# A change to a kernel

A Trainium2 kernel in Tile for eight cores. Each change is traced through the code before it is run; then its result is given, and at the end why.

## The inputs

From the reference program:

~~~python
kernel_name = 'mk_xattn_seq_d2_seqx_r4_47969e'
~~~

The reference program's inputs, by name, type and shape, before any split over the cores:

~~~text
x: bfloat16 [8, 256, 320]
ctx_768: bfloat16 [8, 77, 192]
L0_xattn_Wq: bfloat16 [320, 320]
L0_xattn_Wk: bfloat16 [192, 320]
L0_xattn_Wv: bfloat16 [192, 320]
L0_xattn_Wq_ca: bfloat16 [4, 320]
L0_xattn_Wk_ca: bfloat16 [192, 320]
L0_xattn_Wv_ca: bfloat16 [192, 320]
L0_xattn_Wout: bfloat16 [320, 320]
L0_xattn_b_out: bfloat16 [320]
L1_xattn_Wq: bfloat16 [320, 320]
L1_xattn_Wk: bfloat16 [192, 320]
L1_xattn_Wv: bfloat16 [192, 320]
L1_xattn_Wo: bfloat16 [320, 320]
L1_xattn_bo: bfloat16 [320]
~~~

## The kernel

This version passes the check below. Parts that the changes do not touch are left out, as marked.

~~~python
import math
import ml_dtypes
import numpy as np
from concourse import masks, mybir
from concourse.engine_type import EngineType
from concourse.libnrt import PhysicalAddress, get_dma_mask_from_physical, logical_to_physical_core_id
BF = mybir.dt.bfloat16
F32 = mybir.dt.float32
U32 = mybir.dt.uint32
# ... lines 10 to 16 stand in the diff
C_M8, C_SEL, C_MROW, C_S4, C_RS, C_W = 0, 24, 29, 30, 34, 290
def _consts():
    c = np.zeros((128, C_W), np.float32)
    p = np.arange(128)
    for k in range(3):
        for h in range(8):
            c[:, C_M8 + 8 * k + h] = ((128 * k + p) // 40 == h) & (128 * k + p < 320)
    for r in range(5):
        c[:, C_SEL + r] = p % 32 == r
    c[:, C_MROW] = p % 32 == 8
    for g in range(4):
        c[32 * g + 4, C_S4 + g] = 1.0
    for j in range(2):
        for g in range(4):
            for t in range(4):
                c[73 + t, C_RS + 128 * j + 32 * g + 4 * j + t] = 1.0
    idx = np.linspace(0, 191, 256).astype(np.int64)
    e = np.zeros((128, 2, 256), np.float32)
    for q in range(256):
        e[idx[q] % 128, idx[q] // 128, q] = 1.0
    return c.astype(ml_dtypes.bfloat16), e.astype(ml_dtypes.bfloat16)
def kernel(tc, ins, outs):
    nc = tc.nc
    out = outs[0]
    PE, ACT, DVE, POOL, SP = nc.tensor, nc.scalar, nc.vector, nc.gpsimd, nc.sync
    cnp, enp = _consts()
    cdram = nc.inline_tensor(cnp, name="kconst")
# ... lines 44 to 50 stand in the diff
            return sb.tile(shape, dt, name=name)
        def tM(name, shape):
            return pM.tile(shape, F32, name=name, tag="M")
        def tA(name, shape):
            return pA.tile(shape, F32, name=name, tag="A")
        def tT(name, shape):
            return pT.tile(shape, BF, name=name, tag="T")
        xq = S([128, 2, 384], "xq")
        ctxn = S([77, 192], "ctxn")
        cst = S([128, C_W], "cst")
        idt = S([128, 128], "idt")
        ex = S([128, 2, 256], "ex")
        wqca = S([4, 384], "wqca")
        wq, wout = S([128, 3, 384], "wq"), S([128, 3, 384], "wout")
# ... lines 65 to 67 left out
        wkca, wvca = S([96, 2, 384], "wkca"), S([96, 2, 384], "wvca")
        w2 = S([33, 384], "w2")
        bo33 = S([33, 320], "bo33")
        warm = S([128, 256], "warm")
        DVE.memset(warm[:], 0.0)
        DVE.memset(xq[:, :, 320:384], 0.0)
        DVE.memset(wqca[:, 320:384], 0.0)
        masks.make_identity(nc, idt[:])
        def zero(eng, ap):
            eng.memset(ap.bitcast(U32), 0)
        zero(POOL, wq[64:128, 2, 0:320])
        zero(POOL, wq[:, :, 320:384])
        POOL.memset(wkca[:, :, 320:384], 0.0)
        zero(POOL, wout[64:128, 2, 0:320])
        POOL.memset(wout[:, :, 320:384], 0.0)
        POOL.memset(wvca[:, :, 320:384], 0.0)
        POOL.memset(w2[32:33, 320:384], 0.0)
# ... lines 85 to 92 stand in the diff
            def ld320(eng, t, name):
                eng.dma_start(out=t[:, 0:2, 0:320], in_=ins[name][0:256, :].rearrange("(c p) d -> p c d", p=128))
                eng.dma_start(out=t[0:64, 2, 0:320], in_=ins[name][256:320, :])
            def ld192(eng, t, name):
                eng.dma_start(out=t[:, :, 0:320], in_=ins[name].rearrange("(c p) d -> p c d", p=96))
            ld320(SP, wq, "L0_xattn_Wq")
            ld192(SP, wk, "L0_xattn_Wk")
            ld192(SP, wkca, "L0_xattn_Wk_ca")
            ld192(SP, wv, "L0_xattn_Wv")
            ld320(SP, wout, "L0_xattn_Wout")
            ld192(SP, wvca, "L0_xattn_Wv_ca")
            SP.dma_start(out=w2[32:33, 0:320], in_=ins["L0_xattn_b_out"][:].unsqueeze(0))
            SP.dma_start(out=ex[:], in_=edram[:, :, :])
            ld192(SP, wk1, "L1_xattn_Wk")
            ld320(SP, wq1, "L1_xattn_Wq")
            ld192(SP, wv1, "L1_xattn_Wv")
# ... lines 109 to 115 stand in the diff
        v0x = S([73, 8, 41], "v0x")
        g2blk = S([128, 3, 8, 32], "g2blk")
        xg = S([128, 2, 8, 33], "xg")
        wk1p = S([96, 2, 20, 32], "wk1p")
        wq1p = S([128, 3, 20, 32], "wq1p")
        v1x = S([77, 20, 17], "v1x")
        m1pad = S([128, 2, 128], "m1pad")
        hsn = S([128, 2, 384], "hsn")
        on = S([128, 2, 384], "on")
        p2t = S([33, 256], "p2t")
        k1m = S([128, 4, 77], "k1m")
        every = S([128, 2, 7, 320], "every")
        xt = S([128, 3, 256], "xt")
        u = S([128, 256], "u")
        ca1a = S([128, 2, 192], "ca1a")
        ctxt = S([96, 2, 77], "ctxt")
        wqt = S([128, 3, 320], "wqt")
        g2s = S([128, 3, 32], "g2s")
        k0p = S([128, 4, 73], "k0p")
        k1p = S([128, 5, 77], "k1p")
        q0t = S([128, 2, 4, 128], "q0t")
        ca2A, ca2B = S([128, 2, 128], "ca2A"), S([128, 2, 64], "ca2B")
        ecA, ecB = S([128, 4, 2, 2, 128], "ecA"), S([128, 4, 2, 2, 64], "ecB")
        mt0, mt1 = S([128, 2, 128], "mt0"), S([128, 2, 128], "mt1")
        e0 = S([73, 2, 2, 4, 128], "e0")
        hst = S([128, 3, 2, 128], "hst")
        x1t = S([128, 3, 2, 128], "x1t")
        q1t = S([128, 2, 5, 128], "q1t")
        e1 = S([77, 2, 4, 5, 128], "e1")
        ot = S([128, 3, 2, 128], "ot")
        fin = S([128, 2, 320], "fin")
# ... lines 147 to 152 stand in the diff
        zero(POOL, m0pad[:])
# ... lines 154 to 166 stand in the diff
                    out=wqcablk[:, c, :].rearrange("p (g w) -> p g w", g=4)[:, :, 0:8].rearrange("p g (j t) -> p g j t", j=2),
                    in0=T["pwc"][:, c, :].unsqueeze(1).unsqueeze(1).to_broadcast([128, 4, 2, 4]),
                    in1=cst[:, C_M8 + 8 * c:C_M8 + 8 * c + 8].rearrange("p (g j) -> p g j", j=2).unsqueeze(3).to_broadcast([128, 4, 2, 4]),
                    op=OP.mult)
        def ptw(co):
            if co == 0:
                T["ptw"] = tT("ptw", [128, 3, 320])
            for ci in range(3):
                n = 128 if ci < 2 else 64
                PE.transpose(T["ptw"][:, co, 128 * ci:128 * ci + n], wq[0:n, ci, 128 * co:128 * co + 128], idt[0:n, 0:n])
        def pc1():
            T["pc1"] = [tM("pc1", [128, 2, 256]) for _ in range(4)]
            for j in range(2):
                for g in range(4):
                    PE.matmul(T["pc1"][g][:, j, :], lhsT=ca1a[32 * g:32 * g + 32, j, 0:128], rhs=u[32 * g:32 * g + 32, :],
                              start=True, stop=True, tile_position=(32 * g, 0))
        def redA(g):
            DVE.tensor_reduce(out=mpad[:, 0:2, 32 * g + 8], in_=T["pc1"][g][:], axis=AX.X, op=OP.max, negate=True)
        def pc1b(g):
            T["pc1b", g] = tM("pc1b", [128, 256])
            for j in range(2):
# ... lines 188 to 208 stand in the diff
                              rhs=ca[32 * g:32 * g + 32, :, :], start=True, stop=True, tile_position=(32 * g, 0))
# ... lines 210 to 230 stand in the diff
                for k in range(2):
                    PE.matmul(T["pk0"][:, c, :], lhsT=wkp[:, k, 2 * c:2 * c + 2, :], rhs=ctxt[:, k, 0:73], start=k == 0, stop=k == 1)
        def pq0(t, cs):
            if cs[0] == 0:
                T["pq0", t] = tA("pq0", [128, 4, 128])
# ... lines 236 to 251 stand in the diff
                    out=g2blk[0:r, c, h0:h0 + n, :],
                    in0=g2s[0:r, c, :].unsqueeze(1).to_broadcast([r, n, 32]),
                    in1=cst[0:r, C_M8 + 8 * c + h0:C_M8 + 8 * c + h0 + n].unsqueeze(2).to_broadcast([r, n, 32]),
                    op=OP.mult)
        def pxg(kt):
            T["pxg", kt] = tA("pxg", [128, 8, 32])
            for c in range(3):
                PE.matmul(T["pxg", kt][:], lhsT=xt[:, c, 128 * kt:128 * kt + 128], rhs=g2blk[:, c], start=c == 0, stop=c == 2)
        def pv0():
            T["pv0"] = tA("pv0", [73, 320])
            for k in range(2):
                PE.matmul(T["pv0"][:], lhsT=ctxt[:, k, 0:73], rhs=wv[:, k, :], start=k == 0, stop=k == 1)
        def ps0(t):
            T["ps0", t] = [tM("ps0", [128, 4, 73]) for _ in range(2)]
            for c in range(4):
                for j in range(2):
                    PE.matmul(T["ps0", t][j][:, c, :], lhsT=q0t[64 * j:64 * j + 64, t, c, :], rhs=k0p[64 * j:64 * j + 64, c, :],
                              start=True, stop=True, tile_position=(64 * j, 0))
        def red0(t, j):
            DVE.tensor_reduce(out=m0pad[:, t, 32 * j:32 * j + 4], in_=T["ps0", t][j][:], axis=AX.X, op=OP.max, negate=True)
        def mT(pad, t):
            T["mt"] = tT("ptm", [128, 128])
            PE.transpose(T["mt"][:], pad[:, t, :], idt[:])
        def mTc(dst, t):
            DVE.tensor_copy(out=dst[:, t, :], in_=T["mt"][:])
        def pe0(t):
            ps = T["pe0", t] = [tM("pe0", [73, 4, 128]) for _ in range(2)]
            for c in range(4):
                for j in range(2):
                    PE.matmul(ps[j][:, c, :], lhsT=k0p[64 * j:64 * j + 64, c, :], rhs=q0t[64 * j:64 * j + 64, t, c, :],
                              start=c == 0, stop=False, tile_position=(64 * j, 0))
        def pe0m(t):
            ps = T["pe0", t]
            for c in range(4):
                for j in range(2):
                    PE.matmul(ps[j][:, c, :], lhsT=cst[32 * j:32 * j + 32, C_SEL + c:C_SEL + c + 1].to_broadcast([32, 73]),
                              rhs=mt0[32 * j:32 * j + 32, t, :], start=False, stop=c == 3, tile_position=(32 * j, 0))
        def exp0(t, j):
            ACT.activation(out=e0[:, t, j], in_=T["pe0", t][j][:], func=AF.Exp)
        def po0(t):
            po = T["po0", t] = tA("po0", [128, 8, 41])
            for j in range(2):
                for c in range(4):
                    PE.matmul(po[:, 2 * c + j, :], lhsT=e0[:, t, j, c, :], rhs=v0x[:, 2 * c + j, :], start=True, stop=True)
        def nrm0(t):
            r0 = S([128, 8], f"r0_{t}", F32)
            DVE.reciprocal(r0[:], T["po0", t][:, :, 40])
            DVE.tensor_tensor(out=hsn[:, t, 0:320].rearrange("p (h d) -> p h d", h=8), in0=T["po0", t][:, :, 0:40],
                              in1=r0[:].unsqueeze(2).to_broadcast([128, 8, 40]), op=OP.mult)
        def pth(t):
            T["pth"] = tT("pth", [128, 3, 128])
# ... lines 303 to 309 stand in the diff
            for h in range(8):
                for kt in range(2):
                    PE.matmul(T["poz", s][:, h, :], lhsT=ec[:, h // 2, kt, h % 2, :], rhs=xg[:, kt, h, :], start=kt == 0, stop=kt == 1)
        def sm_a(s):
            n = 128 if s == 0 else 64
            po = T["poz", s]
            rz = S([n, 8], f"rz{s}", F32)
            DVE.reciprocal(rz[:], po[:, :, 32])
            tm = S([n, 8, 32], f"tm{s}", F32)
            DVE.tensor_tensor(out=tm[:], in0=po[:, :, 0:32], in1=rz[:].unsqueeze(2).to_broadcast([n, 8, 32]), op=OP.mult)
            s2 = S([n, 32], f"s2{s}", F32)
            DVE.tensor_reduce(out=s2[:], in_=tm[:].rearrange("p h j -> p j h"), axis=AX.X, op=OP.add)
            m2 = S([n, 8], f"m2{s}", F32)
            s2v = s2[:].rearrange("p (h t) -> p h t", t=4)
            DVE.tensor_reduce(out=m2[:], in_=s2v, axis=AX.X, op=OP.max)
            DVE.tensor_tensor(out=s2v, in0=s2v, in1=m2[:].unsqueeze(2).to_broadcast([n, 8, 4]), op=OP.subtract)
            T["e2", s] = S([n, 8, 4], f"e2{s}", F32)
            T["s2v", s] = s2v
        def sm_e(s):
            ACT.activation(out=T["e2", s][:], in_=T["s2v", s], func=AF.Exp)
        def sm_b(s):
            n = 128 if s == 0 else 64
            d2 = S([n, 8], f"d2{s}", F32)
            e2 = T["e2", s]
            DVE.tensor_reduce(out=d2[:], in_=e2[:], axis=AX.X, op=OP.add)
            DVE.reciprocal(d2[:], d2[:])
# ... lines 336 to 345 stand in the diff
                for k in range(2):
                    PE.matmul(T["pk1"][:, g, :], lhsT=wk1p[:, k, 4 * g:4 * g + 4, :], rhs=ctxt[:, k, :], start=k == 0, stop=k == 1)
        def pv1():
            T["pv1"] = tA("pv1", [77, 320])
            for k in range(2):
                PE.matmul(T["pv1"][:], lhsT=ctxt[:, k, :], rhs=wv1[:, k, :], start=k == 0, stop=k == 1)
        def pp2(t):
            p = T["pp2"] = tA("pp2", [32, 128])
            PE.matmul(p[:], lhsT=T["p2", 0][:], rhs=ex[:, 0, 128 * t:128 * t + 128], start=True, stop=t == 0)
            if t == 1:
# ... lines 356 to 371 stand in the diff
            pq = T["pq1", t] = [tA("pq1", [128, 3, 128]) for _ in range(2)]
            for g in range(5):
                for k in range(3):
                    PE.matmul(pq[g // 3][:, g % 3, :], lhsT=wq1p[:, k, 4 * g:4 * g + 4, :], rhs=x1t[:, k, t, :], start=k == 0, stop=k == 2)
        def q1c(t):
            ACT.copy(out=q1t[:, t, 0:3, :], in_=T["pq1", t][0][:])
            DVE.tensor_copy(out=q1t[:, t, 3:5, :], in_=T["pq1", t][1][:, 0:2, :])
        def ps1(t, gs):
            for g in gs:
                T["ps1", t, g] = tM("ps1", [128, 5, 77])
            for c in range(5):
                for g in gs:
                    PE.matmul(T["ps1", t, g][:, c, :], lhsT=q1t[32 * g:32 * g + 32, t, c, :], rhs=k1p[32 * g:32 * g + 32, c, :],
                              start=True, stop=True, tile_position=(32 * g, 0))
        def red1(t, g):
            DVE.tensor_reduce(out=m1pad[:, t, 32 * g:32 * g + 5], in_=T["ps1", t, g][:], axis=AX.X, op=OP.max, negate=True)
        def pe1(t, g):
            tl = T["pe1", t, g] = tM("pe1", [77, 4, 128])
            for c in range(4):
                PE.matmul(tl[:, c, :], lhsT=k1p[32 * g:32 * g + 32, c, :], rhs=q1t[32 * g:32 * g + 32, t, c, :],
                          start=c == 0, stop=False, tile_position=(32 * g, 0))
            for c in range(4):
                PE.matmul(tl[:, c, :], lhsT=cst[32 * g:32 * g + 32, C_SEL + c:C_SEL + c + 1].to_broadcast([32, 77]),
                          rhs=mt1[32 * g:32 * g + 32, t, :], start=False, stop=c == 3, tile_position=(32 * g, 0))
        def exp1(t, g):
            ACT.activation(out=e1[:, t, g, 0:4, :], in_=T["pe1", t, g][:], func=AF.Exp)
        def pez(t):
            tz = T["pez", t] = tA("pe1z", [77, 4, 128])
            for g in range(4):
                PE.matmul(tz[:, g, :], lhsT=k1m[:, g, :], rhs=q1t[:, t, 4, :], start=g == 0, stop=False)
        def pezm(t):
            for g in range(4):
                PE.matmul(T["pez", t][:, g, :], lhsT=cst[:, C_S4 + g:C_S4 + g + 1].to_broadcast([128, 77]), rhs=mt1[:, t, :], start=False, stop=g == 3)
        def expz(t):
            ACT.activation(out=e1[:, t, :, 4, :], in_=T["pez", t][:], func=AF.Exp)
        def po1(t, gs):
            if gs[0] == 0:
                T["po1", t] = tA("po1", [128, 16, 17])
            for g in gs:
                for c in range(4):
                    PE.matmul(T["po1", t][:, 4 * c + g, :], lhsT=e1[:, t, g, c, :], rhs=v1x[:, 4 * c + g, :], start=True, stop=True)
        def po1z(t):
            T["po1z", t] = tA("po1z", [128, 4, 17])
            for g in range(4):
                PE.matmul(T["po1z", t][:, g, :], lhsT=e1[:, t, g, 4, :], rhs=v1x[:, 16 + g, :], start=True, stop=True)
        def nrm1(t):
            r1 = S([128, 16], f"r1_{t}", F32)
            DVE.reciprocal(r1[:], T["po1", t][:, :, 16])
            DVE.tensor_tensor(out=on[:, t, 0:256].rearrange("p (h d) -> p h d", h=16), in0=T["po1", t][:, :, 0:16],
                              in1=r1[:].unsqueeze(2).to_broadcast([128, 16, 16]), op=OP.mult)
        def nrm1z(t):
            r1 = S([128, 4], f"r1z_{t}", F32)
            DVE.reciprocal(r1[:], T["po1z", t][:, :, 16])
            DVE.tensor_tensor(out=on[:, t, 256:320].rearrange("p (h d) -> p h d", h=4), in0=T["po1z", t][:, :, 0:16],
                              in1=r1[:].unsqueeze(2).to_broadcast([128, 4, 16]), op=OP.mult)
        def pto(t):
            T["pto", t] = tT("pto", [128, 2, 128])
            for c in range(2):
                PE.transpose(T["pto", t][:, c, :], on[:, t, 128 * c:128 * c + 128], idt[:])
            DVE.tensor_copy(out=ot[:, 0:2, t, :], in_=T["pto", t][:])
        def ptoz(t):
            T["ptoz", t] = tT("ptoz", [128, 128])
            PE.transpose(T["ptoz", t][:], on[:, t, 256:384], idt[:])
            DVE.tensor_copy(out=ot[:, 2, t, :], in_=T["ptoz", t][:])
        def pf(t):
            p = T["pf", t] = tA("pf", [128, 320])
            PE.matmul(p[:], lhsT=p2t[:, 128 * t:128 * t + 128], rhs=bo33[:], start=True, stop=False)
            for c in range(3):
                n = 128 if c < 2 else 64
                PE.matmul(p[:, 128 * c:128 * c + n], lhsT=x1t[:, c, t, :], rhs=idt[:, 0:n], start=False, stop=False)
        def pfo(t, ks):
            for k in ks:
                PE.matmul(T["pf", t][:], lhsT=ot[:, k, t, :], rhs=wo1[:, k, :], start=False, stop=k == 2)
# ... lines 445 to 633 stand in the diff
            for t in range(2):
                recv = cc.sems[t]
                for arm in tc.SwitchCoreId([EngineType.Pool], n=128):
                    r = arm.logical % 8
                    base = arm.logical - r
                    if r == 0:
                        tot = 0
                        for s in range(1, 8):
                            src = logical_to_physical_core_id(base + s, arm.node_id_4)
                            tot += bin(get_dma_mask_from_physical(src, int(arm))).count("1")
# ... lines 644 to 651 left out
        for t in range(2):
            SP.dma_start(out=od[t, :, 0, :], in_=fin[:, t, :])
            SP.dma_start(out=od[t, :, 1:8, :], in_=every[:, t])
~~~

## The check

Each version is built for the chip and then run in the instruction-level simulator with its race detector on. The run must end, and the outputs must be finite and agree with the reference within bounds. A version can fail by a data race, a semaphore race, a deadlock, NaN or inf, wrong values, a read of memory that it has not written, or a refusal by the build. The simulator fills memory that was never written with NaN and refuses most reads of bytes that still belong to an earlier tile. Tile gives a tile its slot at its first write; tiles of one tag take their slots in the order in which the code first writes them, while other ready work may be reordered; a deadlock over slots is found when the kernel is built. The race detector takes semaphore waits and drains, with what follows from them, as order. Queue order serves between TensorE's matmuls and transposes, except in the row-tile case below; on another engine it does not order a compute instruction's write after an earlier compute instruction's read, whatever the distance. It also counts as data races, when nothing orders them, two engines on one PSUM bank and 32-partition quadrant, reads included; two matmuls from different row tiles of one tiling mode into one bank and quadrant; and two Pool instructions in which different Q7 cores both read or both write the same 16 partitions, the cores being counted from each operand's start partition. A wait on an engine's compute instruction covers its earlier compute instructions. Most reads of SBUF or PSUM bytes last written under another tensor's name are refused, padding included.

## Change 1, to the kernel above

~~~diff
--- before.py
+++ after.py
@@ -10,7 +10,7 @@
 AF = mybir.ActivationFunctionType
 OP = mybir.AluOpType
 AX = mybir.AxisListType
-N0, N1, N2 = 10, 2, 2
+FILL = {}
 MESH = ("core_a", "core_b", "hbm")
 def input_shard_spec():
     return {"x": (MESH, None, None), "ctx_768": (MESH, None, None)}
@@ -44,7 +44,8 @@
     edram = nc.inline_tensor(enp, name="kexpand")
     R40 = 1.0 / math.sqrt(40.0)
     with tc.sbuf_pool(name="sb", bufs=1) as sb, \
-            tc.psum_pool(name="pM", bufs=5) as pM, \
+            tc.psum_pool(name="pM", bufs=4) as pM, \
+            tc.psum_pool(name="pW", bufs=1) as pW, \
             tc.psum_pool(name="pA", bufs=2) as pA, \
             tc.psum_pool(name="pT", bufs=1) as pT:
         def S(shape, name, dt=BF):
@@ -85,8 +86,9 @@
         zero(POOL, wo1[64:128, 2, :])
         POOL.memset(bo33[0:32, :], 0.0)
         with tc.manual_schedule(engines={EngineType.SP, EngineType.Activation}):
-            SP.dma_start(out=xq[:, :, 0:320], in_=ins["x"][0].rearrange("(t p) d -> p t d", p=128))
-            ACT.dma_start(out=cst[:], in_=cdram[:, :])
+            SP.dma_start(out=xq[:, 0, 0:320], in_=ins["x"][0, 0:128, :])
+            ACT.dma_start(out=xq[:, 1, 0:320], in_=ins["x"][0, 128:256, :])
+            SP.dma_start(out=cst[:], in_=cdram[:, :])
             ACT.dma_start(out=ctxn[:], in_=ins["ctx_768"][0])
             SP.dma_start(out=wqca[:, 0:320], in_=ins["L0_xattn_Wq_ca"][:, :])
             ACT.preload_act_table_set("exp_and_others")
@@ -109,7 +111,8 @@
             ld320(SP, wo1, "L1_xattn_Wo")
             SP.dma_start(out=bo33[32:33, :], in_=ins["L1_xattn_bo"][:].unsqueeze(0))
         wqcablk = S([128, 3, 128], "wqcablk")
-        mpad = S([128, 3, 128], "mpad")
+        mpad = S([128, 2, 128], "mpad")
+        mpadb = S([128, 128], "mpadb")
         wqp = S([128, 3, 8, 64], "wqp")
         wkp = S([96, 2, 8, 64], "wkp")
         m0pad = S([128, 2, 128], "m0pad")
@@ -147,6 +150,7 @@
         T = {}
         zero(DVE, wqcablk[:])
         zero(DVE, mpad[:])
+        zero(DVE, mpadb[:])
         zero(DVE, wqp[:])
         zero(DVE, wkp[:])
         zero(POOL, g2blk[:])
@@ -154,13 +158,17 @@
         POOL.memset(v0x[:], 1.0)
         POOL.memset(xg[:, :, :, 32:33], 1.0)
         POOL.memset(hsn[:, :, 320:384], 0.0)
-        def fill(ap, n):
-            m, w = ap.shape[0], ap.shape[-1]
-            for _ in range(n):
-                PE.matmul(ap, lhsT=warm[:, 0:m], rhs=warm[:, 0:w], start=True, stop=True)
+        POOL.memset(on[:, :, 320:384], 0.0)
+        POOL.memset(p2t[32:33, :], 1.0)
+        pw = pW.tile([128, 512], F32, name="pwarm", tag="W")
         def busy(n, src):
             for _ in range(n):
-                PE.matmul(pw[:], lhsT=src, rhs=warm[:], start=True, stop=True)
+                PE.matmul(pw[:, 0:128], lhsT=src, rhs=warm[:, 0:128], start=True, stop=True)
+        def key(fn, a):
+            return fn.__name__ + "(" + ", ".join(x if isinstance(x, str) else str(list(x)) if isinstance(x, (range, tuple)) else str(x) if isinstance(x, int) else "pad" for x in a) + ")"
+        def P(fn, *a):
+            busy(FILL.get(key(fn, a), 0), warm[:, 0:128])
+            return fn(*a)
         def U_blk():
             for c in range(3):
                 DVE.tensor_tensor(
@@ -188,21 +196,19 @@
                 PE.matmul(T["pc1b", g][64 * j:64 * j + 64, :], lhsT=ca1a[32 * g:32 * g + 32, j, 128:192], rhs=u[32 * g:32 * g + 32, :],
                           start=True, stop=True, tile_position=(32 * g, 64 * j))
         def redB(g):
-            DVE.tensor_reduce(out=mpad[:, 2, 32 * g + 8:32 * g + 9], in_=T["pc1b", g][:], axis=AX.X, op=OP.max, negate=True)
-        def pca2(s, nf=0):
+            DVE.tensor_reduce(out=mpadb[:, 32 * g + 8:32 * g + 9], in_=T["pc1b", g][:], axis=AX.X, op=OP.max, negate=True)
+        def pca2(s):
             n, c0 = (128, 0) if s == 0 else (64, 128)
             pr2 = T["pca2", s] = tA("pca2", [128, 2, n])
-            fill(pr2[:, 0, :], nf)
             for j in range(2):
                 PE.matmul(pr2[:, j, :], lhsT=cst[0:77, C_RS + 128 * j:C_RS + 128 * j + 128], rhs=ctxn[:, c0:c0 + n], start=j == 0, stop=False)
             for j in range(2):
-                PE.matmul(pr2[:, j, :], lhsT=mpad[:, j if s == 0 else 2, :],
+                PE.matmul(pr2[:, j, :], lhsT=mpad[:, j, :] if s == 0 else mpadb[:],
                           rhs=idt[:] if s == 0 else idt[:, 64 * j:64 * j + 64], start=False, stop=j == 1)
-        def pc2(s, gs, nf=0):
+        def pc2(s, gs):
             n, ca = (128, ca2A) if s == 0 else (64, ca2B)
             for g in gs:
                 T["pc2", s, g] = tM("pc2", [128, 2, 2 * n])
-            fill(T["pc2", s, gs[0]][:, 0, :], nf)
             for kt in range(2):
                 for g in gs:
                     PE.matmul(T["pc2", s, g][:, kt, :], lhsT=u[32 * g:32 * g + 32, 128 * kt:128 * kt + 128],
@@ -210,21 +216,22 @@
         def exp2(s, g):
             ec = ecA if s == 0 else ecB
             ACT.activation(out=ec[:, g].rearrange("p k j c -> p k (j c)"), in_=T["pc2", s, g][:], func=AF.Exp)
-        def head4(name, w):
+        def head4(name):
+            w = wkca if name == "k2blk" else wvca
             pk = T[name] = tA("p" + name, [128, 3, 4])
             for c in range(3):
                 for k in range(2):
                     PE.matmul(pk[:, c, :], lhsT=w[:, k, 128 * c:128 * c + 128], rhs=ctxt[:, k, 73:77], start=k == 0, stop=k == 1)
+        def headc(name):
+            T["s" + name] = S([128, 3, 4], "s" + name)
+            ACT.copy(out=T["s" + name][:], in_=T[name][:])
         def headblk(name):
-            o = S([128, 3, 32], name)
-            sk = S([128, 3, 4], "s" + name)
-            ACT.copy(out=sk[:], in_=T[name][:])
+            o = T["b" + name] = S([128, 3, 32], name)
             POOL.tensor_tensor(
                 out=o[:].rearrange("p c (h t) -> p c h t", h=8),
-                in0=sk[:].unsqueeze(2).to_broadcast([128, 3, 8, 4]),
+                in0=T["s" + name][:].unsqueeze(2).to_broadcast([128, 3, 8, 4]),
                 in1=cst[:, C_M8:C_M8 + 24].rearrange("p (c h) -> p c h", h=8).unsqueeze(3).to_broadcast([128, 3, 8, 4]),
                 op=OP.mult)
-            return o
         def pk0():
             T["pk0"] = tA("pk0", [128, 4, 73])
             for c in range(4):
@@ -236,16 +243,17 @@
             for c in cs:
                 for k in range(3):
                     PE.matmul(T["pq0", t][:, c, :], lhsT=wqp[:, k, 2 * c:2 * c + 2, :], rhs=xt[:, k, 128 * t:128 * t + 128], start=k == 0, stop=k == 2)
-        def pg2(k2blk):
+        def pg2():
             pg = T["pg"] = tA("pg2", [128, 3, 32])
             for ci in range(3):
                 n = 128 if ci < 2 else 64
                 for co in range(3):
-                    PE.matmul(pg[0:n, ci, :], lhsT=wqt[:, co, 128 * ci:128 * ci + n], rhs=k2blk[:, co, :], start=co == 0, stop=co == 2)
-        def g2():
+                    PE.matmul(pg[0:n, ci, :], lhsT=wqt[:, co, 128 * ci:128 * ci + n], rhs=T["bk2blk"][:, co, :], start=co == 0, stop=co == 2)
+        def g2c():
             pg = T["pg"]
             ACT.mul(out=g2s[:, 0:2], in_=pg[:, 0:2, :], mul=R40)
             ACT.mul(out=g2s[0:64, 2], in_=pg[0:64, 2, :], mul=R40)
+        def g2():
             for c, (h0, n) in enumerate(((0, 4), (3, 4), (6, 2))):
                 r = 128 if c < 2 else 64
                 POOL.tensor_tensor(
@@ -303,7 +311,7 @@
             for c in range(3):
                 PE.transpose(T["pth"][:, c, :], hsn[:, t, 128 * c:128 * c + 128], idt[:])
         def hstc(t):
-            DVE.tensor_copy(out=hst[:, :, t, :], in_=T["pth"][:])
+            ACT.copy(out=hst[:, :, t, :], in_=T["pth"][:])
         def poz(s):
             ec, n = (ecA, 128) if s == 0 else (ecB, 64)
             T["poz", s] = tA("poz", [n, 8, 33])
@@ -336,10 +344,10 @@
             pp = T["p2", s] = S([n, 32], f"p2{s}")
             DVE.tensor_tensor(out=pp[:].rearrange("p (h t) -> p h t", t=4), in0=e2[:],
                               in1=d2[:].unsqueeze(2).to_broadcast([n, 8, 4]), op=OP.mult)
-        def pw2(v2blk):
+        def pw2():
             T["pw2"] = tA("pw2", [32, 384])
             for c in range(3):
-                PE.matmul(T["pw2"][:], lhsT=v2blk[:, c, :], rhs=wout[:, c, :], start=c == 0, stop=c == 2)
+                PE.matmul(T["pw2"][:], lhsT=T["bv2blk"][:, c, :], rhs=wout[:, c, :], start=c == 0, stop=c == 2)
         def pk1():
             T["pk1"] = tA("pk1", [128, 5, 77])
             for g in range(5):
@@ -356,16 +364,17 @@
                 PE.matmul(p[:], lhsT=T["p2", 1][:], rhs=ex[0:64, 1, 128:256], start=False, stop=True)
         def p2c(t):
             ACT.copy(out=p2t[0:32, 128 * t:128 * t + 128], in_=T["pp2"][:])
-        def px1(t):
-            px = T["px1", t] = tA("px1", [128, 3, 128])
+        def px1i(t):
+            px = T["px1", t] = tM("px1", [128, 3, 128])
             for c in range(3):
                 PE.matmul(px[:, c, :], lhsT=idt[:], rhs=xt[:, c, 128 * t:128 * t + 128], start=c == 0, stop=False)
+        def px1w(t, last):
+            for c in range(3):
+                PE.matmul(T["px1", t][:, c, :], lhsT=w2[:, 128 * c:128 * c + 128], rhs=p2t[:, 128 * t:128 * t + 128], start=False, stop=last and c == 2)
+        def px1(t, last):
             for c in range(3):
                 for k in range(3):
-                    PE.matmul(px[:, c, :], lhsT=wout[:, k, 128 * c:128 * c + 128], rhs=hst[:, k, t, :], start=False, stop=False)
-        def px1w(t):
-            for c in range(3):
-                PE.matmul(T["px1", t][:, c, :], lhsT=w2[:, 128 * c:128 * c + 128], rhs=p2t[:, 128 * t:128 * t + 128], start=False, stop=c == 2)
+                    PE.matmul(T["px1", t][:, c, :], lhsT=wout[:, k, 128 * c:128 * c + 128], rhs=hst[:, k, t, :], start=False, stop=last and c == 2 and k == 2)
         def x1c(t):
             ACT.copy(out=x1t[:, :, t, :], in_=T["px1", t][:])
         def pq1(t):
@@ -445,189 +454,216 @@
         def finc(t):
             ACT.copy(out=fin[:, t, 0:160], in_=T["pf", t][:, 0:160])
             DVE.tensor_copy(out=fin[:, t, 160:320], in_=T["pf", t][:, 160:320])
+        def ptx(t):
+            T["ptx", t] = tT("ptx", [128, 3, 128]) if t == 0 else pA.tile([128, 3, 128], BF, name="ptx", tag="A")
+            for c in range(3):
+                PE.transpose(T["ptx", t][:, c, :], xq[:, t, 128 * c:128 * c + 128], idt[:])
+        def pwc():
+            T["pwc"] = tM("pwqca", [128, 3, 4])
+            for c in range(3):
+                PE.matmul(T["pwc"][:, c, :], lhsT=wqca[:, 128 * c:128 * c + 128], rhs=idt[0:4, 0:4], start=True, stop=True)
+        def pca():
+            T["pca"] = tM("pca", [128, 2, 192])
+            for j in range(2):
+                PE.matmul(T["pca"][:, j, :], lhsT=cst[0:77, C_RS + 128 * j:C_RS + 128 * j + 128], rhs=ctxn[:], start=True, stop=True)
+        def pu(t):
+            T["pu"] = tM("pu", [128, 128])
+            for c in range(3):
+                PE.matmul(T["pu"][:], lhsT=wqcablk[:, c, :], rhs=xt[:, c, 128 * t:128 * t + 128], start=c == 0, stop=c == 2)
+        def uc(t):
+            DVE.tensor_scalar(out=u[:, 128 * t:128 * t + 128], in0=T["pu"][:], scalar1=R40, scalar2=cst[:, C_MROW:C_MROW + 1], op0=OP.mult, op1=OP.add)
+        def pctx():
+            T["pctx"] = tA("pctx", [96, 2, 77])
+            for k in range(2):
+                PE.matmul(T["pctx"][:, k, :], lhsT=ctxn[:, 96 * k:96 * k + 96], rhs=idt[0:77, 0:77], start=True, stop=True)
         def wqtc(co):
             ACT.copy(out=wqt[:, co], in_=T["ptw"][:, co])
         with tc.manual_schedule(engines={EngineType.PE, EngineType.Activation, EngineType.DVE, EngineType.Pool}):
-            pw = tM("pwarm", [128, 256])
-            busy(N0, warm[:, 0:128])
-            pt = tT("ptx", [128, 2, 3, 128])
-            for t in range(2):
-                for c in range(3):
-                    PE.transpose(pt[:, t, c, :], xq[:, t, 128 * c:128 * c + 128], idt[:])
-            DVE.tensor_copy(out=xt[:, :, 0:128], in_=pt[:, 0])
-            ACT.copy(out=xt[:, :, 128:256], in_=pt[:, 1])
-            T["pwc"] = tA("pwqca", [128, 3, 4])
-            for c in range(3):
-                PE.matmul(T["pwc"][:, c, :], lhsT=wqca[:, 128 * c:128 * c + 128], rhs=idt[0:4, 0:4], start=True, stop=True)
-            pr = tA("pca", [128, 2, 192])
-            for j in range(2):
-                PE.matmul(pr[:, j, :], lhsT=cst[0:77, C_RS + 128 * j:C_RS + 128 * j + 128], rhs=ctxn[:], start=True, stop=True)
+            busy(18, warm[:, 0:128])
+            P(ptx, 0)
+            P(ptx, 1)
+            DVE.tensor_copy(out=xt[:, :, 0:128], in_=T["ptx", 0][:])
+            ACT.copy(out=xt[:, :, 128:256], in_=T["ptx", 1][:])
+            P(pwc)
+            P(pca)
             U_blk()
-            ACT.copy(out=ca1a[:], in_=pr[:])
-            busy(N1, xq[:, 0, 0:128])
-            pu = tA("pu", [128, 256])
-            for c in range(3):
-                PE.matmul(pu[:], lhsT=wqcablk[:, c, :], rhs=xt[:, c, :], start=c == 0, stop=c == 2)
-            DVE.tensor_scalar(out=u[:], in0=pu[:], scalar1=R40, scalar2=cst[:, C_MROW:C_MROW + 1], op0=OP.mult, op1=OP.add)
-            pc = tA("pctx", [96, 2, 77])
-            for k in range(2):
-                PE.matmul(pc[:, k, :], lhsT=ctxn[:, 96 * k:96 * k + 96], rhs=idt[0:77, 0:77], start=True, stop=True)
-            ACT.copy(out=wqp[:, :, :, 0:40], in_=wq[:, :, 0:320].rearrange("p c (h d) -> p c h d", h=8))
-            ACT.copy(out=ctxt[:], in_=pc[:])
+            ACT.copy(out=ca1a[:], in_=T["pca"][:])
+            P(pu, 0)
+            uc(0)
+            P(pu, 1)
+            uc(1)
+            P(pctx)
+            ACT.copy(out=ctxt[:], in_=T["pctx"][:])
+            POOL.tensor_copy(out=wqp[:, :, :, 0:40], in_=wq[:, :, 0:320].rearrange("p c (h d) -> p c h d", h=8))
+            P(pc1)
+            P(head4, "k2blk")
+            headc("k2blk")
+            headblk("k2blk")
             POOL.tensor_copy(out=wkp[:, :, :, 0:40], in_=wk[:].rearrange("p c (h d) -> p c h d", h=8))
-            ptw(0)
-            ptw(1)
-            pc1()
-            ptw(2)
             for co in range(3):
-                wqtc(co)
+                P(ptw, co)
+            ACT.copy(out=wqt[:], in_=T["ptw"][:])
             for g in range(4):
                 redA(g)
-            head4("k2blk", wkca)
-            k2blk = headblk("k2blk")
-            pc1b(0)
-            pq0(0, range(4))
+            P(pq0, 0, range(4))
             ACT.copy(out=q0t[:, 0], in_=T["pq0", 0][:])
-            pc1b(1)
-            pg2(k2blk)
+            P(pc1b, 0)
+            P(pg2)
+            g2c()
             g2()
-            pc1b(2)
-            pk0()
+            P(pc1b, 1)
+            P(pk0)
             ACT.mul(out=k0p[:], in_=T["pk0"][:], mul=R40)
-            pc1b(3)
+            P(pc1b, 2)
+            P(pq0, 1, range(4))
+            ACT.copy(out=q0t[:, 1], in_=T["pq0", 1][:])
+            P(pc1b, 3)
             for g in range(4):
                 redB(g)
+            P(pca2, 0)
+            ACT.copy(out=ca2A[:], in_=T["pca2", 0][:])
+            P(head4, "v2blk")
+            headc("v2blk")
+            headblk("v2blk")
+            P(pc2, 0, (0, 1))
+            exp2(0, 0)
+            P(pca2, 1)
+            DVE.tensor_copy(out=ca2B[:], in_=T["pca2", 1][:])
+            exp2(0, 1)
+            P(ps0, 0)
+            red0(0, 0)
+            red0(0, 1)
+            P(pc2, 0, (2, 3))
+            exp2(0, 2)
+            exp2(0, 3)
+            for kt in range(2):
+                P(pxg, kt)
+                DVE.tensor_copy(out=xg[:, kt, :, 0:32], in_=T["pxg", kt][:])
+            P(ps0, 1)
+            red0(1, 0)
+            red0(1, 1)
+            P(mT, m0pad, 0)
+            mTc(mt0, 0)
             zero(POOL, wk1p[:])
             POOL.tensor_copy(out=wk1p[:, :, :, 0:16], in_=wk1[:].rearrange("p c (h d) -> p c h d", h=20))
             zero(POOL, wq1p[:])
             POOL.tensor_copy(out=wq1p[:, 0:2, :, 0:16], in_=wq1[:, 0:2, :].rearrange("p c (h d) -> p c h d", h=20))
             POOL.tensor_copy(out=wq1p[0:64, 2, :, 0:16], in_=wq1[0:64, 2, :].rearrange("p (h d) -> p h d", h=20))
-            POOL.memset(p2t[32:33, :], 1.0)
             POOL.memset(v1x[:], 1.0)
             zero(POOL, m1pad[:])
-            POOL.memset(on[:, :, 320:384], 0.0)
             POOL.memset(k1m[:], 0.0)
-            pca2(0, 4)
-            ACT.copy(out=ca2A[:], in_=T["pca2", 0][:])
-            head4("v2blk", wvca)
-            v2blk = headblk("v2blk")
-            pv0()
+            P(pc2, 1, (0, 1))
+            P(pc2, 1, (2, 3))
+            for g in range(4):
+                exp2(1, g)
+            P(pv0)
             DVE.tensor_copy(out=v0x[:, :, 0:40], in_=T["pv0"][:].rearrange("p (h d) -> p h d", h=8))
-            pc2(0, (0, 1), 2)
-            exp2(0, 0)
-            pca2(1)
-            ACT.copy(out=ca2B[:], in_=T["pca2", 1][:])
-            exp2(0, 1)
-            pc2(0, (2, 3))
-            exp2(0, 2)
-            exp2(0, 3)
-            pq0(1, range(4))
-            DVE.tensor_copy(out=q0t[:, 1], in_=T["pq0", 1][:])
-            ps0(0)
-            red0(0, 0)
-            red0(0, 1)
-            for kt in range(2):
-                pxg(kt)
-                DVE.tensor_copy(out=xg[:, kt, :, 0:32], in_=T["pxg", kt][:])
-            pc2(1, (0, 1))
-            pc2(1, (2, 3))
-            for g in range(4):
-                exp2(1, g)
-            mT(m0pad, 0)
-            mTc(mt0, 0)
-            pw2(v2blk)
-            DVE.tensor_copy(out=w2[0:32, :], in_=T["pw2"][:])
-            ps0(1)
-            red0(1, 0)
-            red0(1, 1)
-            poz(0)
-            pe0(0)
-            pe0m(0)
+            P(poz, 0)
+            sm_a(0)
+            P(mT, m0pad, 1)
+            mTc(mt0, 1)
+            P(pe0, 0)
+            P(pe0m, 0)
             exp0(0, 0)
             exp0(0, 1)
-            sm_a(0)
-            mT(m0pad, 1)
-            mTc(mt0, 1)
-            pk1()
-            ACT.mul(out=k1p[:], in_=T["pk1"][:], mul=0.25)
-            poz(1)
-            pe0(1)
-            pe0m(1)
             sm_e(0)
+            P(pw2)
+            P(pe0, 1)
+            P(pe0m, 1)
             exp0(1, 0)
             exp0(1, 1)
+            P(po0, 0)
+            nrm0(0)
             sm_b(0)
-            po0(0)
-            nrm0(0)
+            DVE.tensor_copy(out=w2[0:32, :], in_=T["pw2"][:])
+            P(px1i, 0)
+            P(pth, 0)
+            hstc(0)
+            P(pp2, 0)
+            p2c(0)
+            P(px1, 0, False)
+            P(px1w, 0, True)
+            P(poz, 1)
+            x1c(0)
+            P(pk1)
+            ACT.mul(out=k1p[:], in_=T["pk1"][:], mul=0.25)
+            P(po0, 1)
+            nrm0(1)
+            P(pth, 1)
+            hstc(1)
             sm_a(1)
-            pth(0)
-            hstc(0)
             sm_e(1)
-            pv1()
-            ACT.copy(out=v1x[:, :, 0:16], in_=T["pv1"][:].rearrange("p (h d) -> p h d", h=20))
+            sm_b(1)
+            P(pq1, 0)
+            q1c(0)
+            P(px1i, 1)
+            P(px1, 1, False)
+            P(ps1, 0, range(4))
+            for g in range(4):
+                red1(0, g)
+            P(pp2, 1)
+            p2c(1)
+            P(px1w, 1, True)
+            x1c(1)
             for g in range(4):
                 POOL.tensor_copy(out=k1m[32 * g:32 * g + 32, g, :], in_=k1p[32 * g:32 * g + 32, 4, :])
             for t in range(2):
                 zero(POOL, every[:, t])
-            po0(1)
-            pp2(0)
-            p2c(0)
-            nrm0(1)
-            sm_b(1)
-            px1(0)
-            px1w(0)
-            x1c(0)
-            pth(1)
-            hstc(1)
-            pq1(0)
-            q1c(0)
-            ps1(0, range(4))
-            for g in range(4):
-                red1(0, g)
-            pp2(1)
-            p2c(1)
-            px1(1)
-            px1w(1)
-            x1c(1)
-            mT(m1pad, 0)
+            P(pq1, 1)
+            q1c(1)
+            P(pv1)
+            ACT.copy(out=v1x[:, :, 0:16], in_=T["pv1"][:].rearrange("p (h d) -> p h d", h=20))
+            P(ps1, 1, (0, 1))
+            P(mT, m1pad, 0)
             mTc(mt1, 0)
-            pq1(1)
-            q1c(1)
-            for g in range(4):
-                ps1(1, (g,))
-                red1(1, g)
-            pez(0)
-            pezm(0)
-            for g in range(4):
-                pe1(0, g)
-                exp1(0, g)
+            P(pe1, 0, 0)
+            exp1(0, 0)
+            P(pe1, 0, 1)
+            exp1(0, 1)
+            red1(1, 0)
+            red1(1, 1)
+            P(ps1, 1, (2,))
+            red1(1, 2)
+            P(pe1, 0, 2)
+            exp1(0, 2)
+            P(pe1, 0, 3)
+            exp1(0, 3)
+            P(ps1, 1, (3,))
+            red1(1, 3)
+            P(pez, 0)
+            P(pezm, 0)
             expz(0)
-            mT(m1pad, 1)
+            P(mT, m1pad, 1)
             mTc(mt1, 1)
-            pez(1)
-            pezm(1)
-            po1(0, range(4))
+            P(pe1, 1, 0)
+            exp1(1, 0)
+            P(po1, 0, range(4))
             nrm1(0)
-            for g in range(4):
-                pe1(1, g)
-                exp1(1, g)
+            P(pe1, 1, 1)
+            exp1(1, 1)
+            P(pe1, 1, 2)
+            exp1(1, 2)
+            P(pe1, 1, 3)
+            exp1(1, 3)
+            P(pto, 0)
+            P(po1z, 0)
+            nrm1z(0)
+            P(pez, 1)
+            P(pezm, 1)
             expz(1)
-            po1z(0)
-            nrm1z(0)
-            pto(0)
-            pf(0)
-            ptoz(0)
-            pfo(0, range(3))
+            P(pf, 0)
+            P(ptoz, 0)
+            P(pfo, 0, range(3))
             finc(0)
-            po1(1, range(4))
+            P(po1, 1, range(4))
             nrm1(1)
-            pto(1)
-            po1z(1)
+            P(pf, 1)
+            P(pto, 1)
+            P(po1z, 1)
             nrm1z(1)
-            pf(1)
-            pfo(1, range(2))
-            ptoz(1)
-            pfo(1, (2,))
+            P(pfo, 1, range(2))
+            P(ptoz, 1)
+            P(pfo, 1, (2,))
             finc(1)
         od = out.rearrange("r (t p) d -> t p r d", p=128)
         with tc.collective(replica_groups=[list(range(8))], shared_outs=[every[:]], sems=2) as cc:
~~~

### Trace

1. The diff, in order.
 - `N0, N1, N2` goes and `FILL = {}` comes in.
 - `pM` drops from 5 to 4 bufs, and `pW` (1) is added beside `pA` (2) and `pT` (1).
 - The `xq` load is split over SP and ACT; `cst` moves to SP.
 - `mpad` becomes two planes, with `mpadb` new and zeroed; `on` and `p2t` memsets move earlier.
 - `fill` goes, `busy` writes `pw[:, 0:128]`, and `key`/`P` wrap the units.
 - `redB` and `pca2` use `mpadb`; `nf` is dropped.
 - `head4`, `headc`, `headblk`, `pg2`, `g2c` and `pw2` pass tiles through `T`.
 - `hstc` moves from DVE to ACT.
 - `px1` becomes `px1i`, `px1w` and `px1`, and its tile goes from tag "A" to tag "M".
 - New units `ptx`, `pwc`, `pca`, `pu`, `uc`, `pctx` appear, and the issue order of PE, ACT, DVE and Pool under `manual_schedule` is rewritten.

2. PSUM total: 4 + 1 + 2 + 1 = 8 banks per partition, which is what the Trainium skill gives. The largest tiles: `pc1` 2·256·4 = 2048 bytes, `pwarm` 512·4 = 2048, `px1` 3·128·4 = 1536, `ps1` 5·77·4 = 1540, `ptw` 3·320·2 = 1920. One bank each, so the pools fit.

3. `P` and `key`: `FILL.get(..., 0)` always gives 0, so `busy(0, ...)` emits nothing. `key` handles str, range, tuple and int, a bool being an int, and a tile handle gives "pad". Only `busy(18, ...)` writes `pw`, from `warm`, which DVE memsets. Nothing reads `pw`. Closed.

4. Are the split `xq` loads complete? Rows 0:128 go to plane 0 and 128:256 to plane 1, columns 0:320; columns 320:384 are memset. `ptx` transposes 128-column slices, all written. `ptx` for t = 1 is a bf16 tile of 768 bytes under tag "A", output and input both bf16. Its reader is ACT, which may read PSUM. Closed.

5. `mpadb`: `zero(DVE, mpadb[:])` precedes `redB`, which writes column 32g+8 on all 128 partitions. `pc1b` fills partitions 0:64 and 64:128 through j = 0, 1, so the reduce reads written bytes. `pca2(1)` uses `mpadb[:]` for both j, as the old index 2 did. `mpad[:, j, :]` has j in 0, 1. Closed.

6. `head4("k2blk")` picks `wkca`, otherwise `wvca`. `headc` stores `T["sk2blk"]` before `headblk` reads it; `T["bk2blk"]` is made before `pg2`, and `T["bv2blk"]` before `pw2`. Pool reads only SBUF: `sk2blk`, `cst`, `g2s`, `wq`. `ACT.copy(out=wqt[:], in_=T["ptw"][:])` reads all three planes, each filled at 0:128, 128:256 and 256:320. Closed.

7. Slots of tag "A" (2). The tight place is `poz(1)`, `pk1`, `po0(1)`. DVE has `nrm0(1)` before `sm_a(1)`, so `poz(1)` is held until after `nrm0(1)`. Can `po0(1)` get a slot? `pk1` is released by `ACT.mul(out=k1p...)`, which follows only `x1c(0)`; allocation is from the free pool, so `po0(1)` can take that one. Then `pq1(0)` needs two slots: `nrm0(1)` and `sm_a(1)` free both without any later PE work. No cycle here.

8. Slots of tag "T" (1): `ptx(0)`, `ptw`, `ptm`, `ptm`, `pth`, `pth`, `ptm` and on. Each is copied out by an instruction that needs no later T tile: `mTc` on DVE, `hstc` on ACT. Closed.

9. Slots of tag "M" (4), first trips. `pwc`, `pca`, `pu(0)`, `pu(1)` fill all four. `pc1` then needs four: readers are `U_blk`, `ACT.copy(out=ca1a...)`, `uc(0)` and `uc(1)`, none behind `pc1`. `pc1b(0..3)` need the four `redA`, which are ready. Closed.

10. Middle trip. `pc2(0,(0,1))` and `ps0(0)` make four; `pc2(0,(2,3))` takes the slots freed by `exp2(0,0)` and `exp2(0,1)`, both earlier on ACT, whose only other need is `ca2A` and `u`. `ps0(1)` waits on `red0(0,*)`. `pe0(0)` and `pe0(1)` use two each and are read by `exp0`. `px1i(0)` takes one; `x1c(0)` reads it after `px1w(0, True)`, with no new M tile between. Closed.

11. `px1` for t = 1. The order is:
`P(px1i, 1)`, `P(px1, 1, False)`, `P(ps1, 0, range(4))`, four `red1(0, g)`, `P(pp2, 1)`, `p2c(1)`, `P(px1w, 1, True)`, `x1c(1)`.
`px1i` does `T["px1", t] = tM("px1", ...)`, so the tile holds one of the four M slots from its first write. Its last PE write is in `px1w(1, True)` and its reader is `x1c(1)`, both after `ps1` on queues whose order is fixed. So it stays live across all of `ps1(0, range(4))`.

12. How many slots does `ps1` need at once? The loop is `for c in range(5): for g in gs:`, g innermost.
 - c = 0, g = 0, 1, 2: first writes of three tiles, taking the other three slots at best. Now four are live: `px1`, `ps1` g0, g1, g2.
 - c = 0, g = 3: the first write of a fifth tile. It must wait for a release.
 Candidates: `px1` is released only after `px1w(1)` and `x1c(1)`; `px1w(1)` is behind this matmul on PE. Tile g0 is released after `red1(0, 0)`, which reads the whole tile, planes c = 1..4 included; those matmuls are also behind the blocked one. The same holds for g1 and g2.
 No release can precede the blocked write.

13. Is there an escape? PE is in `manual_schedule(engines={EngineType.PE, ...})`, so `px1w(1)` cannot be lifted ahead, and it also needs `p2c(1)` from `pp2(1)`, later on PE as well. `pW` is a separate pool with tag "W" and lends nothing to tag "M". The old code drew `px1` from `pA` and had 5 M slots; both changed. The cycle stands.

14. Remaining places, briefly. `ps1(1,(0,1))`, `pe1` and the rest use M tiles singly or in pairs; `ps1(1,(0,1))` tiles are read by `red1(1,0)` and `red1(1,1)`, behind `mTc(mt1, 0)` on DVE, which needs only `mT`. `pe1(0,0)` and `pe1(0,1)` then make four in all, and `exp1` frees two. No second cycle. `pf(1)` and `po1(1)` on two A slots: `pto(1)` uses T, and `po1z(1)` takes the slot freed by `nrm1(1)`. Closed.

15. Weighing. Operands, banks and first reads traced hold. The one fault is the demand for five live M tiles from a pool of four in `ps1(0, range(4))`, with `px1` of t = 1 open. It is met on every schedule and at build time, before any simulated access. The forecast is a slot deadlock found when the kernel is built.

Verdict before the run: it deadlocks (chance of passing: 3 in 100).

### Result

The version deadlocked.

~~~text
concourse.bass_interp.DeadlockException: Deadlock detected!
Tile ps1_706 (needed by I-710, InstMatmult from kernel.py::393) is waiting for a slot of tag 'M' of pool 'pM' (bufs=4); all of that tag's slots are held by ps1_703, ps1_704, ps1_705, px1_690.
If the tiles on a line above must be live at the same time, raise bufs= for their tag or give some of them another tag.
Core 0, ins I-711, InstMatmult from kernel.py::393 deadlocked waiting for instruction I-710, InstMatmult from kernel.py::393 to start in instruction I-711
Core 0, ins I-712, InstMatmult from kernel.py::393 deadlocked waiting for instruction I-711, InstMatmult from kernel.py::393 to start in instruction I-712
Core 0, ins I-717, InstMatmult from kernel.py::393 deadlocked waiting for instruction I-713, InstMatmult from kernels/tile_own_8
~~~

## Trying a fix

Steps 11 to 13 found it: `px1_690` is the open `px1` of t = 1, and `ps1_703` to `ps1_705` fill `bufs=4`, so `ps1_706` (g = 3, I-710) starves. The message's last line is cut. Splitting off g = 3 after a reduction supplies the slot and keeps `px1` early.

~~~diff
--- before.py
+++ after.py
@@ -599,7 +599,9 @@
             P(px1i, 1)
             P(px1, 1, False)
-            P(ps1, 0, range(4))
-            for g in range(4):
+            P(ps1, 0, range(3))
+            for g in range(3):
                 red1(0, g)
+            P(ps1, 0, (3,))
+            red1(0, 3)
             P(pp2, 1)
             p2c(1)
~~~

At most four M tiles are live: `px1` and three `ps1`. The g = 3 tile follows `red1(0, 0)`, which needs only finished matmuls and earlier DVE work. Later, `ps1(1, ...)` and `pe1` peak at four with releases ready, and the A and T orders show no cycle. The remaining risk is a race or bad value that the build-time deadlock hid, since the Pool and ACT orders were also rewritten. A pass is likelier than not. Chance of passing: 77 in 100.

The patched version passed the check.

The run confirms that the slot deadlock is gone and that no race or wrong value lay behind it; the patched version was not run on a chip. The patch cures the fault. It gives up the interleaving of the g = 3 matmuls with the other three row groups, and they now wait for `red1(0, 0)`. That reduction also waits for `zero(POOL, m1pad[:])`, which the text before the run left out; that memset waits for nothing behind the g = 3 matmuls. Moving `P(px1i, 1)` and `P(px1, 1, False)` below the reductions is another place to mend, untested here.

## Why change 1 failed

A tile holds its slot from its first write to its last use, and the tiles of a tag that are live together may not outnumber `bufs`. The rule comes from Tile's slot allocation and the deadlock report. Before the change, `px1` drew from `pA`, its matmuls stood after `ps1(0, range(4))`, and `pM` had five slots.

On a chip. The build stops while the instructions are being ordered, so no program exists and nothing reaches a chip.

The trace in hindsight. The forecast was right. Step 12 decided it; step 11 supplied the open `px1`, and step 13 closed the escapes.

Step 2's list of the largest tiles is incomplete: `pc2` for s = 0, `pq0`, `pe0`, `pe1` and `pe1z` also take 2048 bytes each, more than `px1`, `ps1` and `ptw`. Each still fits one bank, so its conclusion holds. Step 6's list of what Pool reads is incomplete too: Pool also reads `sv2blk`, `wk`, `wk1`, `wq1` and `k1p`, all in SBUF. Step 8's list of copies out of T tiles leaves out those of `ptx(0)`, `pto` and `ptoz` on DVE and of `ptw` on ACT, none of which needs a later T tile.

The message settles the M-slot demand. Step 7 rests on Tile handing `po0(1)` the slot that `pk1` frees. The patched version keeps that order, so its build agrees.

To carry over. When a change shrinks a pool, moves a tile to another tag or moves its first write earlier, count the tag's live tiles wherever a tile stays live across another unit, and include every tile which that unit's inner loop first writes before any of them can be read.
